# A change to a kernel

A Trainium2 kernel in raw Bass for eight cores. Each change is traced through the code before it is run; then its result is given, and at the end why.

## The inputs

From the reference program:

~~~python
kernel_name = 'mk_recurrent_d1_jaxref_4096_84cf19'
def setup_inputs(seed: int = 0):
    np.random.seed(seed)
    _w = jnp.asarray
    def _L0_attn_setup():
        import math
        import jax, jax.numpy as jnp
        import numpy as np
        NUM_HEADS = 32
        HIDDEN = 4096
        HEAD_DIM = HIDDEN // NUM_HEADS
        NEG_INF = -1e+30
        def _alibi_slopes(n: int) -> jnp.ndarray:
            cp2 = 2 ** math.floor(math.log2(n))
            base = 2.0 ** (-2.0 ** (-(math.log2(cp2) - 3)))
            slopes = base ** np.arange(1, cp2 + 1, dtype=np.float64)
            if cp2 != n:
                extra_base = 2.0 ** (-2.0 ** (-(math.log2(2 * cp2) - 3)))
                rem = min(cp2, n - cp2)
                extra = extra_base ** np.arange(1, 1 + 2 * rem, 2, dtype=np.float64)
                slopes = np.concatenate([slopes, extra])
            return jnp.asarray(slopes, dtype=jnp.float32)
        key = jax.random.key(seed)
        k1, k2, k3 = jax.random.split(key, 3)
        B, S = (2, 2048)
        hidden_states = jax.random.normal(k1, (B, S, HIDDEN), dtype=jnp.float32)
        Wqkv = jax.random.normal(k2, (HIDDEN, NUM_HEADS * HEAD_DIM + 2 * HEAD_DIM), dtype=jnp.float32) * 0.02
        Wo = jax.random.normal(k3, (HIDDEN, HIDDEN), dtype=jnp.float32) * 0.02
        return {'hidden_states': hidden_states, 'Wqkv': Wqkv, 'Wo': Wo}
    _L0_attn_in = _L0_attn_setup()
    def _L0_ffn_setup():
        import jax, jax.numpy as jnp
        import numpy as np
        HIDDEN = 4096
        INTER = 11008
        SPARSITY = 0.5
        def _ternary_weight(key, out_dim, in_dim, sparsity):
            k_mask, k_sign = jax.random.split(key)
            nonzero = jax.random.bernoulli(k_mask, 1.0 - sparsity, (out_dim, in_dim))
            sign = jnp.where(jax.random.bernoulli(k_sign, 0.5, (out_dim, in_dim)), 1.0, -1.0)
            return (nonzero * sign).astype(jnp.float32)
        key = jax.random.key(seed)
        kx, kg, ku, kd, ksg, ksu, ksd = jax.random.split(key, 7)
        x = jax.random.normal(kx, (4, 2048, HIDDEN), dtype=jnp.float32)
        Wg = _ternary_weight(kg, INTER, HIDDEN, SPARSITY)
        Wu = _ternary_weight(ku, INTER, HIDDEN, SPARSITY)
        Wd = _ternary_weight(kd, HIDDEN, INTER, SPARSITY)
        ag = jax.random.uniform(ksg, (INTER,), dtype=jnp.float32, minval=0.5, maxval=1.5) / np.sqrt(HIDDEN)
        au = jax.random.uniform(ksu, (INTER,), dtype=jnp.float32, minval=0.5, maxval=1.5) / np.sqrt(HIDDEN)
        ad = jax.random.uniform(ksd, (HIDDEN,), dtype=jnp.float32, minval=0.5, maxval=1.5) / np.sqrt(INTER)
        return {'x': x, 'Wg': Wg, 'Wu': Wu, 'Wd': Wd, 'ag': ag, 'au': au, 'ad': ad}
    _L0_ffn_in = _L0_ffn_setup()
    _d = {
        "L0_attn_hidden_states": _L0_attn_in["hidden_states"],
        "L0_attn_Wqkv": _L0_attn_in["Wqkv"],
        "L0_attn_Wo": _L0_attn_in["Wo"],
        "L0_ffn_Wg": _L0_ffn_in["Wg"],
        "L0_ffn_Wu": _L0_ffn_in["Wu"],
        "L0_ffn_Wd": _L0_ffn_in["Wd"],
        "L0_ffn_ag": _L0_ffn_in["ag"],
        "L0_ffn_au": _L0_ffn_in["au"],
        "L0_ffn_ad": _L0_ffn_in["ad"],
    }
    _x0 = _d["L0_attn_hidden_states"]
    _d["L0_attn_hidden_states"] = jax.random.normal(jax.random.fold_in(jax.random.key(seed), 1), (2, 4096, 4096), dtype=_x0.dtype)
    del _x0
    return _d
~~~

## The kernel

This version passes the check below. Parts that the changes do not touch are left out, as marked.

~~~python
import math
from contextlib import ExitStack
import numpy as np
import concourse.bass as bass
import concourse.mybir as mybir
from concourse.bass_utils import run_bass_kernel_spmd
F32 = mybir.dt.float32
BF16 = mybir.dt.bfloat16
AF = mybir.ActivationFunctionType
ALU = mybir.AluOpType
AX = mybir.AxisListType
B, S, HID, NH, DH, INTER = 2, 4096, 4096, 32, 128, 11008
HC = HID // 128
IC = INTER // 128
NBLK = S // 128
OWN = 32
TQ = NBLK * OWN
OTH = 128 - OWN
SCALE = 1.0 / math.sqrt(DH)
EPS = 1e-5
# ... lines 21 to 27 stand in the diff
LNM = 14
def _alibi_slopes(n=NH):
    cp2 = 2 ** math.floor(math.log2(n))
    base = 2.0 ** (-(2.0 ** (-(math.log2(cp2) - 3))))
    slopes = base ** np.arange(1, cp2 + 1, dtype=np.float64)
    if cp2 != n:
        extra_base = 2.0 ** (-(2.0 ** (-(math.log2(2 * cp2) - 3))))
        rem = min(cp2, n - cp2)
        extra = extra_base ** np.arange(1, 1 + 2 * rem, 2, dtype=np.float64)
# ... lines 37 to 39 left out
NCH = (16, 32)
def width(half, c):
    return 512 - 32 * (c - 16 * half) if c >= 16 * half else 512
UOFF = ([], [])
UTOT = []
for _h in (0, 1):
    _o = 0
    for _c in range(NCH[_h]):
        UOFF[_h].append(_o)
        _o += width(_h, _c)
# ... lines 50 to 55 stand in the diff
    if n % 2 == 1:
        return t
    return t // 2 if t % 2 == 0 else None
M = {}
_c = 16512
def _put(name, nbytes):
    global _c
    M[name] = _c
    _c = (_c + nbytes + 31) // 32 * 32
_put("ones_bf", 256); _put("I_bf", 256); _put("idf", 512)
# ... lines 66 to 71 stand in the diff
M["ktsb"] = 85376
M["vk"] = 93568
M["u0"] = 101760
M["u1"] = 119168
M["acc"] = 169344
M["mb"] = 173440
# ... lines 78 to 86 stand in the diff
M["wkv"] = 150912
M["xcv"] = 167296
assert M["xcv"] + 16384 <= M["at"]
M["atT"] = 101760
M["wo"] = 167296
M["sst"] = 183680
M["hA"] = 19840
M["hB"] = 191872
M["hC"] = 101760
M["wd"] = 159104
M["gE"] = 181632
M["sE"] = 183680
M["xE"] = 187776
assert M["xE"] + 4096 <= 191872 and M["hB"] + 18 * 2048 <= 229344
WDP = ((0, 22), (22, 44), (44, 65), (65, 86))
HLOADS = [("hA", 0, 10), ("hA", 10, 20), ("hA", 20, 30), ("hA", 30, 40),
          ("hB", 40, 49), ("hB", 49, 58),
          ("hC", 58, 67), ("hC", 67, 76), ("hC", 76, 86)]
S_BK = (4, 5)
PV_BK, RS_BK = 6, 7
def main_items():
    ffn = [(kind, ic) for ic in range(IC) for kind in ("g", "u")]
    items, done = ffn[:FIRST] + [("q", 0)], FIRST
# ... lines 110 to 116 stand in the diff
    return items + ffn[done:]
ITEMS = main_items()
NPAIR = 32 * len(ITEMS)
def other_runs(x):
    runs, o = [], 256 * x
    while o < 256 * (x + 1):
        blk, r = o // OTH, o % OTH
        n = min(OTH - r, 256 * (x + 1) - o)
        whole = (256 * (x + 1) - o) // OTH
        if r == 0 and whole > 1:
            runs.append((o - 256 * x, whole * OTH, blk, 0, whole))
            o += whole * OTH
        else:
            runs.append((o - 256 * x, n, blk, r, 1))
            o += n
    return runs
def x_buf(i):
    return i % 3 if i < 8 else i % 2
def x_turn(i):
# ... lines 136 to 141 stand in the diff
    def main(upto):
        nonlocal pos
        if upto > pos:
            ev.append(("m", pos, upto))
            pos = upto
    def release():
        nonlocal released
        if pending:
            ev.append(("gate", pending.pop()))
        while released < pos // 32:
            if ITEMS[released][0] == "u" and pending:
                ev.append(("gate", pending.pop()))
            ev.append(("rel", released))
            if ITEMS[released][0] == "g":
                pending.append(released)
            released += 1
    def turn(i, pairs, last):
        for g in range(8):
            if g == 7 and i + 1 < 32:
                ev.append(("ln", i + 1))
            ev.append(("tr", i, g))
            release()
            main(pos + (pairs if g < 7 else last))
    ev.append(("ln", 0))
    for i in range(8):
        ev.append(("nm", i))
        if i >= 4:
            ev.append(("mh", (i - 4) // 2, 0, 16 * (i % 2), 16 * (i % 2) + 16))
        turn(i, 0, 0)
        if i in (3, 7):
            ev.append(("kv", i // 4))
    ev.append(("mh", 0, 1, 0, 32))
    ev.append(("mh", 1, 1, 0, 32))
    pos = 64
    for i in range(8, 32):
        ev.append(("nm", i))
        turn(i, 1, LNM - 7)
        if i % 2 == 1:
            ev.append(("kv", 2 + (i - 8) // 2))
    for q in range(8):
        ev.append(("vt", q))
# ... lines 183 to 212 stand in the diff
    release()
    return ev
def build_nc():
    nc = bass.Bass("TRN2", target_bir_lowering=False)
    def din(name, shape):
        return nc.dram_tensor(name, shape, F32, kind="ExternalInput").ap()
    x_own = din("x_own", [TQ, HID])
    x_oth = din("x_oth", [S - TQ, HID])
    x_ownT = din("x_ownT", [HC, 128, TQ])
    wq4 = din("wq4", [NH, 128, HC, 128])
# ... lines 223 to 226 left out
    wo4 = din("wo4", [HC, 128, NH, 128])
# ... lines 228 to 231 left out
    maskd = din("maskd", [128, OWN])
# ... lines 233 to 235 left out
    at_d = nc.dram_tensor("at_d", [NH, 128, TQ], BF16, kind="Internal").ap()
    s_d = nc.dram_tensor("s_d", [HC, 128, TQ], F32, kind="Internal").ap()
    def sb(name, shape, dt, at=None, off=0):
        return nc.alloc_sbuf_tensor_at(name, shape, dt, offset=M[at or name] + off).ap()
    ones_bf = sb("ones_bf", [128, 128], BF16)
# ... lines 241 to 247 left out
    mask = sb("mask", [128, OWN], F32)
# ... lines 249 to 253 left out
    mx = sb("mx", [128, 4], F32)
    mhi = sb("mhi", [128, 4], BF16)
    mlo = sb("mlo", [128, 4], BF16)
    xn = sb("xn", [128, HC, TQ], BF16)
    ktsb = sb("ktsb", [128, S], BF16)
    vk = sb("vk", [128, NBLK, 128], BF16)
    ub = [sb("u0", [128, UTOT[0]], F32), sb("u1", [128, UTOT[1]], F32)]
    pb = [sb("p0", [128, 2 * UTOT[0]], BF16, at="u0"),
          sb("p1", [128, 2 * UTOT[1]], BF16, at="u1")]
    acc = sb("acc", [128, 2, 512], F32)
# ... lines 264 to 270 stand in the diff
    xtile = [sb(f"xtile{i}", [128, HID], F32, at="xtile", off=i * 16384) for i in (0, 1)]
    xtile.append(sb("xtile2", [128, HID], F32, at="xcv"))
    xntok = sb("xntok", [128, HID], BF16)
    vT = sb("vT", [128, S], BF16)
    wkv = sb("wkv", [128, 2, HC, 128], BF16)
    xcv = sb("xcv", [128, HC, 256], BF16)
    atT = sb("atT", [128, NH, TQ], BF16)
    wo = sb("wo", [128, 2, HC, 128], BF16)
    sst = sb("sst", [128, 2, TQ], F32)
# ... lines 280 to 287 left out
        reg = "hA" if ic < 40 else "hB" if ic < 58 else "hC"
        t, o = hreg[reg]
        return t[:, ic - o, 512 * half:512 * half + 512]
    ktv = ktsb.rearrange("d (j r) -> d j r", r=128)
    vTv = vT.rearrange("d (j r) -> d j r", r=128)
    P = nc.alloc_psum_tensor("P", [128, 8, 512], F32).ap()
    est = ExitStack()
    SM = {}
    names = ["c0", "c1", "c2", "c3", "c4", "c5", "c6", "c7", "ones",
# ... lines 297 to 303 stand in the diff
             "xl0", "xl1", "out0", "out1"]
    names += [f"hl{j}" for j in range(len(HLOADS))]
# ... lines 306 to 311 stand in the diff
            consts = ((idf, ident), (ag_t, agd), (au_t, aud), (ad_t, addv), (kpos, kposd),
                      (mask, maskd))
            for j, (dst, src) in enumerate(consts):
                q.dma_start(dst[:], src[:, :]).then_inc(SM[f"c{j}"], 16)
            def x_load(i):
                src = (x_own[i * 128:(i + 1) * 128, :] if i < 8
                       else x_oth[(i - 8) * 128:(i - 7) * 128, :])
# ... lines 319 to 331 stand in the diff
                                    ).then_inc(SM["atl"], 16)
            def h_store(ic):
                q.wait_ge(SM["h"], ic + 1)
                q.dma_start(h_d[ic, :, :], hst[:, ic % 2, :]).then_inc(SM[f"hd{ic % 2}"], 16)
            x_load(0)
            x_load(1)
            x_load(2)
            for ev in sched:
# ... lines 340 to 347 stand in the diff
            q.wait_ge(SM["hd1"], 16 * 43)
            q.wait_ge(SM["fm"], len(ITEMS))
            for j, (reg, lo, hi) in enumerate(HLOADS[:6]):
                t, o = hreg[reg]
                q.dma_start(t[:, lo - o:hi - o, :],
                            h_d[lo:hi, :, :].rearrange("c p t -> p c t")
                            ).then_inc(SM[f"hl{j}"], 16)
            for oc in range(HC):
                q.wait_ge(SM["oa"], oc + 1)
                q.wait_ge(SM["ob"], oc + 1)
                q.dma_start(s_d[oc, :, :], sst[:, oc % 2, :]).then_inc(SM[f"sd{oc % 2}"], 16)
            for j, (reg, lo, hi) in enumerate(HLOADS):
# ... lines 360 to 383 left out
        def _(g):
# ... lines 385 to 388 left out
            for k, (kind, idx) in enumerate(ITEMS):
                if k == 0:
                    g.wait_ge(SM["x0"], 32)
                elif k == 2:
                    g.wait_ge(SM["x0"], 48)
                elif k >= RING:
# ... lines 395 to 397 left out
            g.wait_ge(SM["at"], NU)
# ... lines 399 to 402 left out
                            ).then_inc(SM[f"wo{oc % 2}"], 16)
            g.wait_ge(SM["om"], HC)
            for oc in range(HC):
                for pc, (lo, hi) in enumerate(WDP):
                    if oc >= 1:
                        g.wait_ge(SM["dm"], 4 * (oc - 1) + pc + 1)
                    g.dma_start(wd[:, pc, 0:hi - lo, :], wd4[oc, :, lo:hi, :]
                                ).then_inc(SM[f"wd{pc}"], 16)
        @block.tensor
# ... lines 412 to 418 stand in the diff
                if k >= 2:
                    t.wait_ge(SM["trev"], k - 1)
                for c in range(4):
                    cc = 4 * g + c
                    ins = t.matmul(P[:, S_BK[k % 2], c * 128:(c + 1) * 128],
                                   xntok[:, cc * 128:(cc + 1) * 128], I_bf[:],
                                   start=True, stop=True)
                ins.then_inc(SM["trp"], 1)
            def kv(x):
# ... lines 428 to 431 left out
                for f in range(2):
                    for cc in range(HC):
                        if x < 2:
                            out = P[:, (PV_BK, RS_BK)[f], :]
                            rhs = xn[:, cc, 512 * x:512 * x + 512]
                        else:
                            out = P[:, (PV_BK, RS_BK)[f], 0:256]
                            rhs = xcv[:, cc, :]
                        ins = t.matmul(out, wkv[:, f, cc, :], rhs,
                                       start=(cc == 0), stop=(cc == HC - 1))
                    ins.then_inc(SM["kv"], 1)
            def vt(q):
# ... lines 444 to 448 left out
                for c in range(4):
                    j = 4 * q + c
                    ins = t.matmul(P[:, S_BK[q % 2], c * 128:(c + 1) * 128],
                                   vT[:, j * 128:(j + 1) * 128], I_bf[:], start=True, stop=True)
                ins.then_inc(SM["vtp"], 1)
            def main_half(k, half, lo, hi):
# ... lines 455 to 457 left out
                for cc in range(lo, hi):
                    ins = t.matmul(P[:, 2 * k + half, :], wring[:, k, cc, :],
                                   xn[:, cc, 512 * half:512 * half + 512],
                                   start=(cc == 0), stop=(cc == HC - 1))
                if half == 1 and hi == HC:
                    ins.then_inc(SM["fm"], 1)
            def main(lo, hi):
                for p in range(lo, hi):
                    k, cc = p // 32, p % 32
                    st = 2 * (k % 2)
                    if cc == 0:
                        t.wait_ge(SM[f"w{k % RING}"], 16 * (k // RING + 1))
                        if k >= 2:
                            kind, idx = ITEMS[k - 2]
                            t.wait_ge(SM[{"q": "qt", "g": "gg", "u": "h"}[kind]], idx + 1)
                    for half in range(2):
                        ins = t.matmul(P[:, st + half, :], wring[:, k % RING, cc, :],
                                       xn[:, cc, 512 * half:512 * half + 512],
# ... lines 476 to 548 stand in the diff
                elif ev[0] == "kv":
                    kv(ev[1])
                elif ev[0] == "vt":
                    vt(ev[1])
                elif ev[0] == "mh":
# ... lines 554 to 569 stand in the diff
            for oc in range(HC):
                t.wait_ge(SM[f"wo{oc % 2}"], 16 * (oc // 2 + 1))
                if oc >= 4:
                    t.wait_ge(SM["oa"], oc - 3)
                    t.wait_ge(SM["ob"], oc - 3)
                for cc in range(NH):
                    for half in range(2):
                        ins = t.matmul(P[:, (2 * oc + half) % 8, :], wo[:, oc % 2, cc, :],
                                       atT[:, cc, 512 * half:512 * half + 512],
                                       start=(cc == 0), stop=(cc == NH - 1))
                ins.then_inc(SM["om"], 1)
            t.wait_ge(SM["oa"], HC)
            t.wait_ge(SM["ob"], HC)
            first_ic = {lo: j for j, (_, lo, _) in enumerate(HLOADS)}
            for oc in range(HC):
                if oc >= 4:
                    t.wait_ge(SM["gE"], 2 * oc - 6)
                for pc, (lo, hi) in enumerate(WDP):
                    t.wait_ge(SM[f"wd{pc}"], 16 * (oc + 1))
                    for ic in range(lo, hi):
                        if oc == 0 and ic in first_ic:
                            t.wait_ge(SM[f"hl{first_ic[ic]}"], 16)
                        for half in range(2):
                            ins = t.matmul(P[:, 2 * (oc % 4) + half, :], wd[:, pc, ic - lo, :],
                                           hview(ic, half), start=(ic == 0), stop=(ic == IC - 1))
                            if ic == IC - 1 and half == 0:
                                ins.then_inc(SM["ea"], 1)
                    ins.then_inc(SM["dm"], 1)
# ... lines 598 to 603 stand in the diff
            nac = [0]
            def ln(i):
                v.wait_ge(SM[f"x{x_buf(i)}"], 16 * x_turn(i))
                for j in range(8):
                    ins = v.bn_stats(bst[:, i % 2, j * 6:(j + 1) * 6],
                                     xtile[x_buf(i)][:, j * 512:(j + 1) * 512])
                ins.then_inc(SM["bs"], 1)
                v.wait_ge(SM["bs"], i + 1)
                v.bn_aggr(mv[:, i % 2, :], bst[:, i % 2, :]).then_inc(SM["mvs"], 1)
# ... lines 613 to 615 left out
            def nm(i):
# ... lines 617 to 619 left out
                v.tensor_scalar(xntok[:], xtile[x_buf(i)][:], mv[:, i % 2, 0:1],
                                rstd[:, i % 2, 0:1], ALU.subtract, ALU.mult
                                ).then_inc(SM["xn"], 1)
            def head_bias(h):
                v.tensor_scalar(skp[:, h % 2, :], kpos[:], float(SLOPES[h]), None, ALU.mult
                                ).then_inc(SM["skp"], 1)
            def shift(n, c):
                half = n % 2
                N = width(half, c)
                o = UOFF[half][c]
                if c == 0:
                    v.wait_ge(SM["mbe"], n + 1)
# ... lines 632 to 645 stand in the diff
                    if n >= 2:
                        v.wait_ge(SM["tm"], n - 1)
                    ins = v.tensor_copy(acc[:, n % 2, :], ub[half][:, o:o + N])
                else:
                    v.wait_ge(SM["ac"], nac[0])
                    ins = v.tensor_tensor(acc[:, n % 2, 512 - N:512],
                                          acc[:, n % 2, 512 - N:512], ub[half][:, o:o + N],
                                          ALU.max)
                ins.then_inc(SM["ac"], 1)
                nac[0] += 1
# ... lines 656 to 690 stand in the diff
                v.scalar_tensor_tensor(sgs[:, :, :], sgs[:, :, :], 1.0, P[:, st:st + 2, :],
                                       ALU.add, ALU.mult).then_inc(SM["gg"], 1)
            def ffn(k, ic):
                st = 2 * (k % 2)
                v.wait_ge(SM["fm"], k + 1)
                v.wait_ge(SM["gg"], ic + 1)
                if ic >= 2:
                    v.wait_ge(SM[f"hd{ic % 2}"], 16 * (ic // 2))
                v.scalar_tensor_tensor(hst[:, ic % 2, :].rearrange("p (b k) -> p b k", k=512),
                                       P[:, st:st + 2, :], au_t[:, ic:ic + 1],
                                       sgs[:, :, :], ALU.mult, ALU.mult
                                       ).then_inc(SM["h"], 1)
            v.wait_ge(SM["c1"], 16)
            v.wait_ge(SM["c2"], 16)
            v.tensor_scalar(ag_t[:], ag_t[:], 0.5, None, ALU.mult).then_inc(SM["cs"], 1)
            v.wait_ge(SM["cs"], 1)
            v.tensor_tensor(au_t[:], au_t[:], ag_t[:], ALU.mult).then_inc(SM["cs"], 1)
            v.wait_ge(SM["cs"], 2)
            head_bias(0)
            for ev in sched:
                if ev[0] == "ln":
# ... lines 712 to 724 stand in the diff
                    ffn(ev[1], ITEMS[ev[1]][1])
            for oc in range(HC):
                v.wait_ge(SM["om"], oc + 1)
                if oc >= 2:
                    v.wait_ge(SM[f"sd{oc % 2}"], 16 * (oc // 2))
                v.tensor_copy(sst[:, oc % 2, 512:1024], P[:, (2 * oc + 1) % 8, :]
                              ).then_inc(SM["ob"], 1)
            for e in range(2 * HC):
                oc, half = e // 2, e % 2
                v.wait_ge(SM["gE"], e + 1)
                v.wait_ge(SM[f"sl{half}"], 16 * (oc + 1))
                v.tensor_tensor(sE[:, half, :], gE[:], sE[:, half, :], ALU.mult
# ... lines 737 to 739 left out
                v.tensor_tensor(xE[:, half, :], xE[:, half, :], sE[:, half, :], ALU.add
                                ).then_inc(SM["o"], 1)
        @block.scalar
        def _(s):
# ... lines 744 to 753 left out
            def tr(i, g):
# ... lines 755 to 763 left out
                s.activation(dst, P[:, S_BK[k % 2], :].rearrange("p (c t) -> p c t", t=128),
                             AF.Copy).then_inc(SM["trev"], 1)
            def kv(x):
                for f, dst in ((0, ktv), (1, vTv)):
                    s.wait_ge(SM["kv"], 2 * x + f + 1)
                    bk = (PV_BK, RS_BK)[f]
                    if x < 2:
                        d = dst[:, 16 * x:16 * x + 16, 0:OWN]
                        src = P[:, bk, :].rearrange("d (j r) -> d j r", r=OWN)
                        ins = s.activation(d, src, AF.Copy)
                    else:
                        for first, n, blk, r, nb in other_runs(x - 2):
                            d = dst[:, blk:blk + nb, OWN + r:OWN + r + n // nb]
                            src = P[:, bk, first:first + n].rearrange("d (j r) -> d j r", j=nb)
                            ins = s.activation(d, src, AF.Copy)
                    ins.then_inc(SM["kve"], 1)
            def vt(q):
                s.wait_ge(SM["vtp"], q + 1)
                s.activation(vk[:, 4 * q:4 * q + 4, :],
                             P[:, S_BK[q % 2], :].rearrange("p (c d) -> p c d", d=128),
                             AF.Copy).then_inc(SM["vte"], 1)
            def qt_out(k, h):
                s.wait_ge(SM["fm"], k + 1)
                if h >= 2:
                    s.wait_ge(SM["s"], 48 * (h - 1))
                s.activation(qt[:, h % 2, :].rearrange("p (b k) -> p b k", k=512),
                             P[:, 2 * (k % 2):2 * (k % 2) + 2, :], AF.Copy,
# ... lines 791 to 807 stand in the diff
                N = width(half, c)
                o = UOFF[half][c]
# ... lines 810 to 826 stand in the diff
                if ic >= 1:
                    s.wait_ge(SM["h"], ic)
                s.activation(sgs[:, :, :], P[:, st:st + 2, :], AF.Tanh,
                             scale=ag_t[:, ic:ic + 1]).then_inc(SM["sil"], 1)
            for ev in sched:
                if ev[0] == "ln":
                    ln(ev[1])
                elif ev[0] == "tr":
                    tr(ev[1], ev[2])
                elif ev[0] == "kv":
# ... lines 837 to 845 stand in the diff
                elif ev[0] == "rel" and ITEMS[ev[1]][0] == "g":
                    ffn(ev[1], ITEMS[ev[1]][1])
            for oc in range(HC):
                s.wait_ge(SM["om"], oc + 1)
                if oc >= 2:
                    s.wait_ge(SM[f"sd{oc % 2}"], 16 * (oc // 2))
                s.activation(sst[:, oc % 2, 0:512], P[:, (2 * oc) % 8, :], AF.Copy
                             ).then_inc(SM["oa"], 1)
            for e in range(2 * HC):
# ... lines 855 to 864 left out
                s.activation(gE[:], P[:, 2 * (oc % 4) + half, :], AF.Silu,
# ... lines 866 to 868 left out
def _rows(c):
    b, p = c // 4, c % 4
    blk = 128 * np.arange(NBLK)[:, None]
    own = blk + OWN * p + np.arange(OWN)[None, :]
    rest = np.concatenate([np.arange(OWN * p), np.arange(OWN * (p + 1), 128)])
    return b, own.reshape(-1), (blk + rest[None, :]).reshape(-1)
def _stage(inputs):
# ... lines 876 to 883 left out
    shared = {
        "wq4": lay(Wqkv[:, :HID].reshape(HC, 128, NH, 128).transpose(2, 1, 0, 3)),
# ... lines 886 to 889 left out
        "wo4": lay(Wo.reshape(NH, 128, HC, 128).transpose(2, 1, 0, 3)),
# ... lines 891 to 896 left out
    for c in range(8):
        b, own, oth = _rows(c)
        keys = np.concatenate([own.reshape(NBLK, OWN), oth.reshape(NBLK, OTH)], axis=1)
        qpos = own.reshape(NBLK, OWN)[0]
        xo = x[b][own]
        in_maps.append({
# ... lines 903 to 922 left out
~~~

## The check

Each version is built for the chip and then run in the instruction-level simulator with its race detector on. The run must end, and the outputs must be finite and agree with the reference within bounds. A version can fail by a data race, a semaphore race, a deadlock, NaN or inf, wrong values, a read of memory that it has not written, or a refusal by the build. The simulator fills memory that was never written with NaN and refuses most reads of bytes that still belong to an earlier tile.

## Change 1, to the kernel above

~~~diff
--- before.py
+++ after.py
@@ -21,7 +21,8 @@
 NEG = -1e30
 NU = 2 * NH
 SLOTS = 32
-LAG = 4
+BOFF = 6
+WOFF = BOFF + 4
 RING = 4
 TAIL = 5
 FIRST = 12
@@ -50,6 +51,8 @@
     UTOT.append(_o)
 def cum(n):
     return 48 * (n // 2) + 16 * (n % 2)
+def rcum(n):
+    return 12 * (n // 2) + 4 * (n % 2)
 def slot_chunk(n, t):
     if n < 0 or n >= NU:
         return None
@@ -66,6 +69,7 @@
 _put("ag_t", 344); _put("au_t", 344); _put("ad_t", 128)
 _put("kpos", 128); _put("skp", 256); _put("mask", 128)
 _put("bst", 384); _put("mv", 16); _put("varp", 8); _put("lcol", 8); _put("rstd", 8)
+_put("zz", 64); _put("i32", 256)
 _put("mx", 16); _put("mhi", 8); _put("mlo", 8)
 assert _c <= 19840, _c
 M["xn"] = 19840
@@ -78,9 +82,11 @@
 M["qt"] = 177536
 M["rz"] = 181632
 M["at"] = 183680
+M["rlo"] = 184704
 M["wring"] = 185728
 M["sgs"] = 218496
 M["hst"] = 222592
+M["pvs"] = 226688
 M["xtile"] = 101760
 M["xntok"] = 134528
 M["vT"] = 142720
@@ -110,7 +116,7 @@
     start = 32 * (FIRST + 1)
     total = 32 * (len(ffn) + NH - TAIL) - start
     for h in range(1, NH):
-        at = start + total * (2 * h - 1) // (NU + 1)
+        at = start + int(total * (2 * h - 1.5) / (NU + 1.3))
         upto = (at // 32 - 1 - h) // 2 * 2
         items += ffn[done:upto] + [("q", h)]
         done = upto
@@ -136,6 +142,9 @@
     return sum(x_buf(j) == x_buf(i) for j in range(i + 1))
 def x_after(i):
     return next((j for j in range(i + 1, 32) if x_buf(j) == x_buf(i)), None)
+def s_banks(sched):
+    uses = [ev for ev in sched if ev[0] in ("a", "top", "spr", "cmb")]
+    return uses, {use: k for k, use in enumerate(uses)}
 def schedule():
     ev = []
     pos, released, pending = 0, 0, []
@@ -183,30 +192,69 @@
         main(pos + 1)
     main(32 * (FIRST + 1))
     release()
-    bound = 12
+    last = 32 * NU + WOFF + 35
+    plan, cost, cols = [], [], []
+    for g in range(last):
+        p, t = g // 32, g % 32
+        head, mid, tail, w, pe = [], [], [], 350, 0
+        wn, wc = (g - WOFF) // 32 - 1, slot_chunk((g - WOFF) // 32 - 1, (g - WOFF) % 32)
+        if t == WOFF % 32 and 1 <= p - 1 <= NU:
+            head += [("pvc", p - 2), ("rh", p - 2)]
+            w += 700
+        c = slot_chunk(p, t)
+        if c is not None:
+            head.append(("a", p, c))
+            w += 350 + int(1.04 * width(p % 2, c))
+            pe += width(p % 2, c)
+        if g >= 1:
+            c0 = slot_chunk((g - 1) // 32, (g - 1) % 32)
+            if c0 is not None:
+                mid.append(("g", (g - 1) // 32, c0))
+        if t == 0 and p % 2 == 0 and p // 2 + 1 < NH and p < NU:
+            mid.append(("hb", p // 2 + 1))
+        if t == 3 and 1 <= p <= NU:
+            mid.append(("mx", p - 1))
+            w += 1300
+        if t == WOFF + 3 and 1 <= p - 1 <= NU:
+            mid.append(("nrm", p - 2))
+            w += 4200
+        bn, bc = (g - BOFF) // 32 - 1, slot_chunk((g - BOFF) // 32 - 1, (g - BOFF) % 32)
+        if bc is not None:
+            mid.append(("b", bn, bc))
+            w += 160 + int(1.04 * width(bn % 2, bc))
+        if c is not None and c >= 16 * (p % 2):
+            mid.append(("k", p, c))
+            w += 190
+        if t == 2 and 1 <= p <= NU:
+            tail.append(("top", p - 1))
+            pe += 2100
+        if t == 4 and 1 <= p <= NU:
+            tail.append(("spr", p - 1))
+            pe += 1050
+        if t == WOFF + 1 and 1 <= p - 1 <= NU:
+            tail.append(("cmb", p - 2))
+            pe += 1024
+        if wc is not None:
+            tail.append(("w", wn, wc))
+            pe += width(wn % 2, wc)
+            if wc % 4 == 3:
+                tail.append(("r", wn, wc // 4))
+                pe += width(wn % 2, wc - 3) + 200
+        plan.append((head + mid, tail))
+        cost.append(w)
+        cols.append(pe)
     start = pos
     total = NPAIR - start - 32 * TAIL
-    for n in range(NU + 1):
-        base = start + total * n // (NU + 1)
-        share = start + total * (n + 1) // (NU + 1) - base - bound
-        load = []
-        for t in range(SLOTS):
-            w = 300
-            for m in (n - 1, n):
-                c = slot_chunk(m, t)
-                w += 0 if c is None else width(m % 2, c)
-            load.append(w)
-        acc = 0
-        for t in range(SLOTS):
-            ev.append(("pair", n, t))
-            release()
-            acc += load[t]
-            main(base + share * acc // sum(load))
-        main(base + share + 8)
-        ev.append(("top", n))
+    whole, done_w, done_pe = 1024 * total + sum(cols), 0, 0
+    for (before, behind), w, pe in zip(plan, cost, cols):
+        ev.extend(before)
         release()
-        main(base + share + bound)
-        ev.append(("spread", n))
+        done_w += w
+        done_pe += pe
+        want = start + (whole * done_w // sum(cost) - done_pe) // 1024
+        main(max(pos, min(start + total, want)))
+        ev.extend(behind)
+    main(start + total)
     while pos < NPAIR:
         main(min(NPAIR, (pos // 32 + 1) * 32))
         release()
@@ -264,7 +312,11 @@
     mb = sb("mb", [128, 2, 512], F32)
     qt = sb("qt", [128, 2, TQ], BF16)
     rz = sb("rz", [128, 512], F32)
-    at = sb("at", [128, 2, 512], BF16)
+    at = sb("at", [128, 512], BF16)
+    rlo = sb("rlo", [128, 512], BF16)
+    pvs = sb("pvs", [128, 512], F32)
+    zz = sb("zz", [128, 32], BF16)
+    i32 = sb("i32", [128, 128], BF16)
     wring = sb("wring", [128, RING, HC, 128], BF16)
     sgs = sb("sgs", [128, 2, 512], F32)
     hst = sb("hst", [128, 2, TQ], BF16)
@@ -297,7 +349,7 @@
              "x0", "x1", "x2", "bs", "mvs", "stat", "ln", "rstd", "xn", "trp", "trev", "wkv", "kv",
              "kve", "vtp", "vte",
              "qt", "skp", "s", "u", "mk", "ac", "acc", "tm", "mxr", "mh", "mx",
-             "mbp", "mbe", "w", "p", "pv", "rs", "rz", "at", "atd0", "atd1",
+             "mbp", "mbe", "w", "p", "pv", "rs", "pvc", "rh", "rl", "rt", "cbe", "rz", "at", "atd",
              "w0", "w1", "w2", "w3", "fm", "sil", "gg", "cs", "h", "hd0", "hd1",
              "atl", "wo0", "wo1", "om", "oa", "ob", "sd0", "sd1",
              "wd0", "wd1", "wd2", "wd3", "ea", "dm", "gE", "gs", "o", "sl0", "sl1",
@@ -306,6 +358,9 @@
     for s_ in names:
         SM[s_] = est.enter_context(nc.semaphore("s_" + s_))
     sched = schedule()
+    s_uses, s_turn = s_banks(sched)
+    def s_bank(*use):
+        return P[:, S_BK[s_turn[use] % 2], :]
     with nc.Block() as block:
         @block.sync
         def _(q):
@@ -319,13 +374,12 @@
                 q.dma_start(xtile[x_buf(i)][:], src).then_inc(SM[f"x{x_buf(i)}"], 16)
             def at_store(m):
                 q.wait_ge(SM["at"], m + 1)
-                q.dma_start(at_d[m // 2, :, 512 * (m % 2):512 * (m % 2) + 512], at[:, m % 2, :]
-                            ).then_inc(SM[f"atd{m % 2}"], 16)
+                q.dma_start(at_d[m // 2, :, 512 * (m % 2):512 * (m % 2) + 512], at[:]
+                            ).then_inc(SM["atd"], 16)
                 if m == NU - 1:
-                    q.wait_ge(SM["atd0"], 16 * NH)
-                    q.wait_ge(SM["atd1"], 16 * NH)
+                    q.wait_ge(SM["atd"], 16 * NU)
                     q.wait_ge(SM["pv"], cum(NU))
-                    q.wait_ge(SM["rs"], NU)
+                    q.wait_ge(SM["rs"], rcum(NU))
                     for j in range(8):
                         q.dma_start(atT[:, 4 * j:4 * j + 4, :],
                                     at_d[4 * j:4 * j + 4, :, :].rearrange("h d t -> d h t")
@@ -340,8 +394,8 @@
                 if ev[0] == "nm" and x_after(ev[1]) is not None:
                     q.wait_ge(SM["xn"], ev[1] + 1)
                     x_load(x_after(ev[1]))
-                elif ev[0] == "spread" and ev[1] >= 1:
-                    at_store(ev[1] - 1)
+                elif ev[0] == "nrm":
+                    at_store(ev[1])
                 elif ev[0] == "rel" and ITEMS[ev[1]][0] == "u":
                     h_store(ITEMS[ev[1]][1])
             q.wait_ge(SM["hd0"], 16 * 43)
@@ -412,7 +466,7 @@
         def _(t):
             t.wait_ge(SM["c6"], 16)
             t.wait_ge(SM["c0"], 16)
-            t.wait_ge(SM["ones"], 1)
+            t.wait_ge(SM["ones"], 3)
             def tr(i, g):
                 k = 8 * i + g
                 t.wait_ge(SM["xn"], i + 1)
@@ -476,73 +530,76 @@
                                        start=(cc == 0), stop=(cc == HC - 1))
                     if cc == HC - 1:
                         ins.then_inc(SM["fm"], 1)
+            def take_bank(*use):
+                k = s_turn[use]
+                if k >= 2:
+                    prev = s_uses[k - 2]
+                    if prev[0] == "a":
+                        t.wait_ge(SM["u"], cum(prev[1]) + prev[2] + 1)
+                    elif prev[0] == "top":
+                        t.wait_ge(SM["mxr"], prev[1] + 1)
+                    elif prev[0] == "spr":
+                        t.wait_ge(SM["mbe"], prev[1] + 1)
+                    else:
+                        t.wait_ge(SM["cbe"], prev[1] + 1)
+                return s_bank(*use)
             def score(n, c):
                 h, half = n // 2, n % 2
-                k = cum(n) + c
                 N = width(half, c)
                 if c == 0:
                     t.wait_ge(SM["qt"], h + 1)
                     if n == 0:
                         t.wait_ge(SM["vte"], 8)
-                    else:
-                        t.wait_ge(SM["mxr"], n)
-                elif c == 1 and n >= 1:
-                    t.wait_ge(SM["mbe"], n)
-                if k >= 2:
-                    t.wait_ge(SM["u"], k - 1)
-                t.matmul(P[:, S_BK[k % 2], 0:N], ktsb[:, c * 128:(c + 1) * 128],
+                bank = take_bank("a", n, c)
+                t.matmul(bank[:, 0:N], ktsb[:, c * 128:(c + 1) * 128],
                          qt[:, h % 2, 512 * half + 512 - N:512 * half + 512],
                          start=True, stop=True).then_inc(SM["s"], 1)
             def weigh(n, c):
                 half = n % 2
-                k = cum(n) + c
                 N = width(half, c)
                 first, last_c = c == 0, c == NCH[half] - 1
-                t.wait_ge(SM["p"], k + 1)
+                t.wait_ge(SM["p"], cum(n) + c + 1)
                 if first and n >= 1:
-                    t.wait_ge(SM["at"], n)
+                    t.wait_ge(SM["pvc"], n)
                 pr = pb[half][:, 2 * UOFF[half][c]:2 * UOFF[half][c] + N]
                 t.matmul(P[:, PV_BK, 512 - N:512], vk[:, c, :], pr, start=first, stop=last_c
                          ).then_inc(SM["pv"], 1)
-            def row_sums(n):
+            def row_sums(n, r):
                 half = n % 2
-                if n >= 1:
-                    t.wait_ge(SM["rz"], n)
-                for c in range(NCH[half]):
+                if r == 0 and n >= 1:
+                    t.wait_ge(SM["rl"], n)
+                work = [(c, c % 4, r == 0 and (half == 1 or c == 0), ones_bf[:, 0:32])
+                        for c in range(4 * r, 4 * r + 4)]
+                if half == 0 and r == 0:
+                    work[1:1] = [(0, g, True, zz[:]) for g in (1, 2, 3)]
+                for c, g, first, wts in work:
                     N = width(half, c)
                     o = 2 * UOFF[half][c]
-                    ins = t.matmul(P[:, RS_BK, 512 - N:512], ones_bf[:], pb[half][:, o:o + N],
-                                   start=(c == 0), stop=(c == NCH[half] - 1))
+                    ins = t.matmul(P[32 * g:32 * g + 32, RS_BK, 512 - N:512], wts,
+                                   pb[half][:, o:o + N], start=first, stop=(c >= NCH[half] - 4))
                 ins.then_inc(SM["rs"], 1)
+            def combine(n):
+                t.wait_ge(SM["rl"], n + 1)
+                bank = take_bank("cmb", n)
+                t.matmul(bank, i32[:], at[:], start=True, stop=False)
+                t.matmul(bank, i32[:], rlo[:], start=False, stop=True).then_inc(SM["rt"], 1)
             def top(n):
                 t.wait_ge(SM["acc"], n + 1)
-                t.wait_ge(SM["u"], cum(n + 1))
+                bank = take_bank("top", n)
                 for b in range(4):
-                    ins = t.transpose(P[:, S_BK[0], b * 128:(b + 1) * 128],
+                    ins = t.transpose(bank[:, b * 128:(b + 1) * 128],
                                       acc[:, n % 2, b * 128:(b + 1) * 128], idf[:])
                 ins.then_inc(SM["tm"], 1)
             def spread(n):
                 t.wait_ge(SM["mx"], n + 1)
+                bank = take_bank("spr", n)
                 for b in range(4):
-                    o = P[:, S_BK[1], b * 128:(b + 1) * 128]
+                    o = bank[:, b * 128:(b + 1) * 128]
                     t.matmul(o, mhi[:, b:b + 1].to_broadcast([128, 128]), I_bf[:],
                              start=True, stop=False)
                     ins = t.matmul(o, mlo[:, b:b + 1].to_broadcast([128, 128]), I_bf[:],
                                    start=False, stop=True)
                 ins.then_inc(SM["mbp"], 1)
-            def pair(n, s_):
-                c = slot_chunk(n, s_)
-                if c is not None:
-                    score(n, c)
-                if n >= 1 and s_ >= LAG:
-                    c = slot_chunk(n - 1, s_ - LAG)
-                    if c is not None:
-                        weigh(n - 1, c)
-            def flush(n):
-                for s_ in range(SLOTS - LAG, SLOTS):
-                    c = slot_chunk(n, s_)
-                    if c is not None:
-                        weigh(n, c)
             for ev in sched:
                 if ev[0] == "tr":
                     tr(ev[1], ev[2])
@@ -554,16 +611,18 @@
                     main_half(*ev[1:])
                 elif ev[0] == "m":
                     main(ev[1], ev[2])
-                elif ev[0] == "pair":
-                    pair(ev[1], ev[2])
+                elif ev[0] == "a":
+                    score(ev[1], ev[2])
                 elif ev[0] == "top":
-                    if ev[1] < NU:
-                        top(ev[1])
-                    if ev[1] >= 1:
-                        flush(ev[1] - 1)
-                        row_sums(ev[1] - 1)
-                elif ev[0] == "spread" and ev[1] < NU:
+                    top(ev[1])
+                elif ev[0] == "spr":
                     spread(ev[1])
+                elif ev[0] == "cmb":
+                    combine(ev[1])
+                elif ev[0] == "w":
+                    weigh(ev[1], ev[2])
+                elif ev[0] == "r":
+                    row_sums(ev[1], ev[2])
             t.wait_ge(SM["atl"], 16 * 8)
             t.wait_ge(SM["h"], IC)
             t.wait_ge(SM["gg"], IC)
@@ -598,6 +657,8 @@
         @block.vector
         def _(v):
             v.memset(ones_bf[:], 1.0).then_inc(SM["ones"], 1)
+            v.memset(zz[:], 0.0).then_inc(SM["ones"], 1)
+            v.memset(i32[:], 1.0 / 32).then_inc(SM["ones"], 1)
             v.wait_ge(SM["c4"], 16)
             v.wait_ge(SM["c5"], 16)
             nmk = [0]
@@ -632,14 +693,17 @@
                     v.wait_ge(SM["ac"], cum(n + 1))
                 v.tensor_tensor(ub[half][:, o:o + N], ub[half][:, o:o + N],
                                 mb[:, n % 2, 512 - N:512], ALU.subtract).then_inc(SM["w"], 1)
+            def masked(n, c):
+                o = UOFF[n % 2][c]
+                v.wait_ge(SM["u"], cum(n) + c + 1)
+                v.tensor_tensor(ub[n % 2][:, o:o + OWN], ub[n % 2][:, o:o + OWN], mask[:],
+                                ALU.add).then_inc(SM["mk"], 1)
             def greatest(n, c):
                 half = n % 2
                 N = width(half, c)
                 o = UOFF[half][c]
                 v.wait_ge(SM["u"], cum(n) + c + 1)
                 if c >= 16 * half:
-                    v.tensor_tensor(ub[half][:, o:o + OWN], ub[half][:, o:o + OWN], mask[:],
-                                    ALU.add).then_inc(SM["mk"], 1)
                     nmk[0] += 1
                     v.wait_ge(SM["mk"], nmk[0])
                 if c == 0:
@@ -656,35 +720,26 @@
                 if c == NCH[half] - 1:
                     v.wait_ge(SM["ac"], nac[0])
                     v.nop().then_inc(SM["acc"], 1)
-            def pair(n, s_):
-                if n < NU and s_ == 0 and n % 2 == 0 and n // 2 + 1 < NH:
-                    head_bias(n // 2 + 1)
-                if n >= 1:
-                    c = slot_chunk(n - 1, s_)
-                    if c is not None:
-                        shift(n - 1, c)
-                c = slot_chunk(n, s_)
-                if c is not None:
-                    greatest(n, c)
             def top(n):
                 v.wait_ge(SM["tm"], n + 1)
                 if n >= 1:
                     v.wait_ge(SM["mbp"], n)
-                v.tensor_reduce(mx[:], P[:, S_BK[0], :].rearrange("p (b k) -> p b k", k=128),
+                v.tensor_reduce(mx[:], s_bank("top", n).rearrange("p (b k) -> p b k", k=128),
                                 AX.X, ALU.max).then_inc(SM["mxr"], 1)
                 v.wait_ge(SM["mxr"], n + 1)
                 v.tensor_copy(mhi[:], mx[:]).then_inc(SM["mh"], 1)
                 v.wait_ge(SM["mh"], n + 1)
                 v.tensor_tensor(mlo[:], mx[:], mhi[:], ALU.subtract).then_inc(SM["mx"], 1)
+            def sums_low(m):
+                v.wait_ge(SM["rh"], m + 1)
+                v.tensor_tensor(rlo[:], P[:, RS_BK, :], at[:], ALU.subtract
+                                ).then_inc(SM["rl"], 1)
             def norm(m):
-                v.wait_ge(SM["rs"], m + 1)
-                v.reciprocal(rz[:], P[:, RS_BK, :]).then_inc(SM["rz"], 1)
+                v.wait_ge(SM["cbe"], m + 1)
+                v.reciprocal(rz[:], rz[:]).then_inc(SM["rz"], 1)
                 v.wait_ge(SM["rz"], m + 1)
-                v.wait_ge(SM["pv"], cum(m + 1))
-                if m >= 2:
-                    v.wait_ge(SM[f"atd{m % 2}"], 16 * (m // 2))
-                v.tensor_tensor(at[:, m % 2, :], P[:, PV_BK, :], rz[:], ALU.mult
-                                ).then_inc(SM["at"], 1)
+                v.wait_ge(SM["pvc"], m + 1)
+                v.tensor_tensor(at[:], pvs[:], rz[:], ALU.mult).then_inc(SM["at"], 1)
             def gate(k, ic):
                 st = 2 * (k % 2)
                 v.wait_ge(SM["sil"], ic + 1)
@@ -712,13 +767,20 @@
                     ln(ev[1])
                 elif ev[0] == "nm":
                     nm(ev[1])
-                elif ev[0] == "pair":
-                    pair(ev[1], ev[2])
-                elif ev[0] == "top":
-                    if ev[1] < NU:
-                        top(ev[1])
-                    if ev[1] >= 1:
-                        norm(ev[1] - 1)
+                elif ev[0] == "k":
+                    masked(ev[1], ev[2])
+                elif ev[0] == "g":
+                    greatest(ev[1], ev[2])
+                elif ev[0] == "hb":
+                    head_bias(ev[1])
+                elif ev[0] == "b":
+                    shift(ev[1], ev[2])
+                elif ev[0] == "mx":
+                    top(ev[1])
+                elif ev[0] == "rh":
+                    sums_low(ev[1])
+                elif ev[0] == "nrm":
+                    norm(ev[1])
                 elif ev[0] == "gate":
                     gate(ev[1], ITEMS[ev[1]][1])
                 elif ev[0] == "rel" and ITEMS[ev[1]][0] == "u":
@@ -791,17 +853,15 @@
                              scale=SCALE).then_inc(SM["qt"], 1)
             def biased(n, c):
                 h, half = n // 2, n % 2
-                k = cum(n) + c
                 N = width(half, c)
                 o = UOFF[half][c]
-                s.wait_ge(SM["s"], k + 1)
+                s.wait_ge(SM["s"], cum(n) + c + 1)
                 if c == 0:
                     s.wait_ge(SM["skp"], h + 1)
                 if n >= 2:
                     s.wait_ge(SM["pv"], cum(n - 2) + c + 1)
-                    if c == 0:
-                        s.wait_ge(SM["rs"], n - 1)
-                s.activation(ub[half][:, o:o + N], P[:, S_BK[k % 2], 0:N], AF.Identity,
+                    s.wait_ge(SM["rs"], rcum(n - 2) + c // 4 + 1)
+                s.activation(ub[half][:, o:o + N], s_bank("a", n, c)[:, 0:N], AF.Identity,
                              bias=skp[:, h % 2, c:c + 1]).then_inc(SM["u"], 1)
             def expo(n, c):
                 half = n % 2
@@ -810,17 +870,22 @@
                 s.wait_ge(SM["w"], cum(n) + c + 1)
                 s.activation(pb[half][:, 2 * o:2 * o + N], ub[half][:, o:o + N], AF.Exp
                              ).then_inc(SM["p"], 1)
-            def pair(n, s_):
-                c = slot_chunk(n, s_)
-                if c is not None:
-                    biased(n, c)
-                if n >= 1:
-                    c = slot_chunk(n - 1, s_)
-                    if c is not None:
-                        expo(n - 1, c)
+            def weighed(m):
+                s.wait_ge(SM["pv"], cum(m + 1))
+                if m >= 1:
+                    s.wait_ge(SM["at"], m)
+                s.activation(pvs[:], P[:, PV_BK, :], AF.Copy).then_inc(SM["pvc"], 1)
+            def sums_high(m):
+                s.wait_ge(SM["rs"], rcum(m + 1))
+                if m >= 1:
+                    s.wait_ge(SM["atd"], 16 * m)
+                s.activation(at[:], P[:, RS_BK, :], AF.Copy).then_inc(SM["rh"], 1)
+            def sums_out(m):
+                s.wait_ge(SM["rt"], m + 1)
+                s.activation(rz[:], s_bank("cmb", m), AF.Copy).then_inc(SM["cbe"], 1)
             def spread(n):
                 s.wait_ge(SM["mbp"], n + 1)
-                s.activation(mb[:, n % 2, :], P[:, S_BK[1], :], AF.Copy).then_inc(SM["mbe"], 1)
+                s.activation(mb[:, n % 2, :], s_bank("spr", n), AF.Copy).then_inc(SM["mbe"], 1)
             def ffn(k, ic):
                 st = 2 * (k % 2)
                 s.wait_ge(SM["fm"], k + 1)
@@ -837,9 +902,17 @@
                     kv(ev[1])
                 elif ev[0] == "vt":
                     vt(ev[1])
-                elif ev[0] == "pair":
-                    pair(ev[1], ev[2])
-                elif ev[0] == "spread" and ev[1] < NU:
+                elif ev[0] == "a":
+                    biased(ev[1], ev[2])
+                elif ev[0] == "b":
+                    expo(ev[1], ev[2])
+                elif ev[0] == "pvc":
+                    weighed(ev[1])
+                elif ev[0] == "rh":
+                    sums_high(ev[1])
+                elif ev[0] == "cmb":
+                    sums_out(ev[1])
+                elif ev[0] == "spr":
                     spread(ev[1])
                 elif ev[0] == "rel" and ITEMS[ev[1]][0] == "q":
                     qt_out(ev[1], ITEMS[ev[1]][1])
~~~

### Trace

1. The diff, hunk by hunk.
 - Constants: `LAG` goes; `BOFF = 6` and `WOFF = BOFF + 4` = 10 arrive, plus `rcum`.
 - Layout: `zz` (64 B), `i32` (256 B), `rlo` at 184704, `pvs` at 226688; `at` shrinks to [128, 512].
 - `main_items`: the position of each "q" item.
 - `s_banks`/`s_bank`: banks 4 and 5 go in turn to "a", "top", "spr" and "cmb".
 - `schedule`: a plan over `range(last)` with events pvc, rh, a, g, hb, mx, nrm, b, k, top, spr, cmb, w, r.
 - Semaphores: `atd0`/`atd1` become `atd`; `pvc`, `rh`, `rl`, `rt`, `cbe` are new.
 - Sync: `at_store` runs on "nrm"; the final waits become `16 * NU` and `rcum(NU)`.
 - Tensor: `take_bank`, `row_sums` in four 32-partition groups of bank 7, `combine`.
 - Vector: two memsets, `masked`, `sums_low`, a new `norm`. Scalar: `weighed`, `sums_high`, `sums_out`.

2. Space. From 16512: ones_bf, I_bf and idf end at 17536; ag_t 17888; au_t 18240; ad_t 18368; kpos 18496; skp 18752; mask 18880; bst 19264; mv, varp, lcol and rstd 19392; zz 19456; i32 19712; mx, mhi and mlo 19808. The limit in `assert _c <= 19840` holds.
 At the upper end, `at` 183680 + 1024 = 184704 = `rlo`; + 1024 = 185728 = `wring`; 218496 `sgs`; 222592 `hst`; 226688 `pvs`; + 2048 = 228736, below 229344. No overlap among live buffers.

3. Does the late `hB` load overwrite `pvs`? `hB` spans 191872 to 228736, so it covers `pvs`. Its load sits in the sync queue after the event loop, behind the `q.wait_ge(SM["at"], m + 1)` of each `at_store`. An emitted norm has therefore finished reading `pvs`. No race for any pass whose norm is emitted.

4. Banks 4 and 5. Use k waits for the reader of use k-2: `u` for a score, `mxr` for top, `mbe` for spread, `cbe` for combine. `s_turn` is built from the same schedule that the PE walks, so the turns agree. The first use, `a(0,0)`, waits `vte` 8, which closes the prologue's use of the banks. The later readers go through `s_bank` with the same key. This closes.

5. Row sums in bank 7. For odd n with r = 0, c = 0..3 each start their own quadrant at width 512. For even n, c = 0 starts quadrant 0 and `zz` starts quadrants 1 to 3 at width 512, using chunk 0 of `pb`, which `weigh` has already waited for. The Trainium skill's PSUM page says that `first_mm` clears a bank in the quadrants written, so the four groups do not disturb each other. Every column is started before a narrower accumulate reaches it. `zz` and `i32` are covered by `t.wait_ge(SM["ones"], 3)`.
 The next pass waits `rl` ≥ n, which follows the ACT read (`rh`) and the DVE read. Those two reads of bank 7 are ordered by `v.wait_ge(SM["rh"], m + 1)`.

6. The combine. `at` holds the bf16 high part and `rlo` the remainder; 1/32 over 128 partitions, each group repeated 32 times, gives the sum of the four groups. `norm(m)` overwrites `at` after `cbe` m+1, hence after `rt`, hence after the PE read. `sums_high(m)` waits `atd` 16·m, so one store at a time is in flight and `atd` is not ambiguous. `rlo` is rewritten behind `rh(m)`, which follows norm m-1. `pvs` is rewritten after `at` ≥ m. All ordered.

7. `ub` reuse. `biased(n, c)` waits `pv` cum(n-2)+c+1 and `rs` rcum(n-2)+c//4+1. Group r of pass n-2 is issued no later than 32(n-1)+10+t+6 = 32n+t-16, before the score at 32n+t, so no cycle arises. The `zz` matmuls read chunk 0 inside group 0, which that wait covers.
 The mask: `masked(n,c)` is in step g and `greatest` in step g+1, ahead of the next "k"; `nmk` thus equals the number of masks issued.
 `head_bias` at t = 0 follows `greatest(p-1, 31)`, whose `u` wait covers the older bias reads.

8. Event times, first trip. For pass 0: scores at g = 0, 2, ..., 30; last greatest at 31; top at 34 (tail), mx at 35, spr at 36 (tail), first shift at 38, first weigh at 42, last weigh at 72, pvc and rh at 74, cmb at 75, nrm at 77. A middle pass n has its nrm at 32(n+2)+13: pass 30 at 1037. Order inside a step is head, mid, main, tail, and each producer precedes its consumer.

9. The last trip. `last = 32 * NU + WOFF + 35` with NU = 64 gives 2048 + 45 = 2093, and `for g in range(last)` ends at g = 2092, which is p = 65, t = 12. For pass 63:
 - last score at 32·63+31 = 2047, last weigh at 32·64+10+31 = 2089, final "r" there too;
 - pvc and rh at t = 10, g = 2090: emitted;
 - cmb at t = 11, g = 2091: emitted;
 - nrm needs `t == WOFF + 3` = 13 with p-2 = 63, so g = 2080+13 = 2093: not reached.
 Question: could another line emit ("nrm", 63)? After the loop come `main(start + total)`, the `while pos < NPAIR` loop and `release()`, which yield only "m", "rel" and "gate" events. None does.

10. Consequence. `("nrm", m)` exists for m = 0..62, so `norm` increments `at` 63 times; no other printed instruction increments it. On sync, `at_store(63)` is never called, and the `if m == NU - 1:` block that issues the `atT` loads with `atl` goes with it. On gpsimd, `g.wait_ge(SM["at"], NU)` needs 64 and sees 63. On the PE, `t.wait_ge(SM["atl"], 16 * 8)` waits for an increment that never comes. `om` therefore never rises, and Vector and Scalar stop at `wait_ge(SM["om"], 1)`.

11. Remaining place: the "q" positions. PE waits `qt` h+1 at step 64h, about h/32.7 of the plan; the item is aimed at (h-0.75)/32.65, which is earlier. The exact pair counts depend on the cost sum and were not totalled; a miss there would also be a stall.

12. Weighing. Banks, buffers and counters close in steps 2 to 8. The certain fault, on every schedule, is the off-by-one in `last`: the final pass is never normalised or stored, and five queues wait on semaphores nobody raises. The run should pass through the attention phase cleanly and then stop before the output projection.

Verdict before the run: it deadlocks (chance of passing: 3 in 100).

### Result

The version deadlocked.

~~~text
DeadlockException: Deadlock detected!
simulate(): machine quiescent with 5 timeline(s) still parked — deadlock:
  Core 0: ACT waits for PE, PE waits for ACT.
  Core 0: ACT is stuck at I-53254 (EventSemaphore, just before kernel.py:851): s_s (Sem127) is 909 and must be >= 912. PE I-17497 (Matmult, kernel.py:554) would add 1, but comes 1 instruction after I-17496, where PE is stuck; 626 more instructions would add to it.
  Core 0: PE is stuck at I-17496 (EventSemaphore, just before kernel.py:554): s_u (Sem128) is 907 and must be >= 908. ACT I-53259 (Activation, kernel.py:864) would add 1, but comes 5 instructions after I-53254, where ACT is stuck; 628 more instructions would add to it.
  Core 0: SP is stuck at I-338 (EventSemaphore, just before kernel.py:377): s_at (Sem148) is 36 and must be >= 37. DVE I-41676 (TensorTensor, kernel.py:742) would add 1, but comes 104 instructions after I-41572, where DVE is stuck; 26 more instructions would add to it.
  Core 0: DVE is stuck at I-41572 (EventSemaphore, just before kernel.py:699): s_u (Sem128) is 907 and must be >= 908. ACT I-53259 (Activation, kernel.py:864) would add 1, but comes 5 instructions after I-53254, where ACT is stuck; 628 more instructions would add to it.
  Core 0: PL is stuck at I-1148 (EventSemaphore, just before kernel.py:451): s_fm (Sem154) is 121 and must be >= 122. PE I-17586 (Matmult, kernel.py:528) would add 1, but comes 90 instructions after I-17496, where PE is stuck; 82 more instructions would add to it.
~~~

## Trying a fix

ACT's wait for `s_s` 912 is `qt_out` of head 20, 48 * 19: the scores of head 18, whose `qt` slot it rewrites, must be done. PE holds at `s_u` 908, since score (37, 29) takes the bank of (37, 27), whose `biased` stands behind ACT's wait. DVE, SP and PL follow. The changed `at` line puts q 20 at item 120, so it ends 3456 pairs past `start`; the cost plan reaches only about 3472 at step 64 * 19. Its aim grows by 182.3 pairs per head, the plan by about 185. Each q item h from 2 must end between steps 64 * (h - 1) and 64 * h. Moving the aim supplies that without weakening the wait. Step 9's missing ("nrm", 63) is a second fault, so `last` needs 36.

~~~diff
--- before.py
+++ after.py
@@ -117,5 +117,5 @@
     total = 32 * (len(ffn) + NH - TAIL) - start
     for h in range(1, NH):
-        at = start + int(total * (2 * h - 1.5) / (NU + 1.3))
+        at = start + int(total * (2 * h - 1.15) / (NU + 0.4))
         upto = (at // 32 - 1 - h) // 2 * 2
         items += ffn[done:upto] + [("q", h)]
@@ -193,5 +193,5 @@
     main(32 * (FIRST + 1))
     release()
-    last = 32 * NU + WOFF + 35
+    last = 32 * NU + WOFF + 36
     plan, cost, cols = [], [], []
     for g in range(last):
~~~

With `last` 2094 the plan stands at about 184.8h - 46 pairs at step 64h. The new aim is 184.8h - 106, and rounding takes at most 63 off, so every q item from head 2 ends some 60 pairs inside both limits. Step 2093 now emits ("nrm", 63), giving `at` 64 and the `atT` loads. No buffer or semaphore is added. The risk left is a race or wrong values in the late passes or the projection. Chance of passing: 85 in 100.

The patched version passed the check.

The run confirms that both deadlocks are gone and that the late passes and the projection hold; it was not run on a chip. Neither edit ran alone. The patch cures both; no overlap or part of the change goes. The aim stays a fit to the plan's costs, unguarded by an assert. "must end between steps 64 * (h - 1) and 64 * h" is too strict below: step 64 * (h - 1) - 4 suffices. It is slightly too loose above: an item that ends in step 64h - 1 is released only after `biased(2h, 0)` in step 64h, so it must end by step 64h - 2.

## Why change 1 failed

The deciding rule comes from the code. With two score banks PE runs at most two scores ahead of ACT, so on ACT the release of q item h must follow every score of head h-2 but the last two, and must precede step 64h.

The old formulas kept this: the item was aimed at the base of pass 2h-1 on the scale that `main` itself walked, 91.6 pairs per pass, and rounding took off at most 63. The change moved the walk to a cost plan and fitted the aim separately.

The second rule: `last` must exceed the step of the final "nrm", 2093. Either fault, the cycle or the missing increment, would hang a chip too.

The trace in hindsight. Step 9 found a real second deadlock, not the one reported: `last` is 2093 and the norm of pass 63 is lost. The message supports it, since 36 + 1 + 26 gives 63 increments of `at`; the patched version lacks that fault.

Step 11 came nearest to the reported one, but tested only that q is early enough ("which is earlier"). It left the pair counts "not totalled" and missed the lower bound, `s` at least 48(h-1).

Step 8's "each producer precedes its consumer" is false: q 20's release precedes scores (37, 27) to (37, 31), which its wait needs.

Step 12's "counters close in steps 2 to 8" and "pass through the attention phase cleanly" are false: ACT stops in pass 37 of 0 to 63.

The failing run left the reuse orders of steps 3 to 7 unfinished; the patched version ran them to the end without a race.

To carry over. When a change re-times items interleaved into in-order queues, check both ends of each item's window: before its first consumer, and late enough that every read of the double buffer it rewrites can finish without work queued behind the item's wait, including rounding such as `// 2 * 2`. Compute the position for a middle item and the last.
